# A change to a kernel

A Trainium2 kernel in raw Bass. Each change is traced through the code before it is run; then its result is given, and at the end why.

## The kernel

This version passes the check below. Parts that the changes do not touch are left out, as marked.

~~~python
from contextlib import ExitStack
import concourse.bass as bass
from concourse import mybir
F32 = mybir.dt.float32
I32 = mybir.dt.int32
BF16 = mybir.dt.bfloat16
ALU = mybir.AluOpType
ACT = mybir.ActivationFunctionType
AX = mybir.AxisListType
P = 128
SHIFTS = (0, -32, -16, -4, -1, 1, 4, 16, 32)
HALO = 32
BIG = 1e30
EPS = 1e-5
def decoder(nc, x, ctx_in, w_qkv, w_out, w_r, w_k, w_v, mu_r, mu_k, gate_w, value_w, gamma, beta,
            in_pat, proc_w, proc_v, out_w, out_pat, out, wave_d, wave_r, upto=99):
    B, L, D = x.shape
    TOK = B * L
    NT = TOK // P
    NG = 4
    G = TOK // NG
    TB = L // P
    S = ctx_in.shape[1]
    SB_ = S - P
    HEADS, HD, SEG, DIL, BLK = 16, 16, 512, 8, 64
    KEYS = SEG // DIL
    NPAIR = HEADS // 2
    NSH = len(SHIFTS)
    W = 64
    C = L // W
    SKEW = 2
    T = S + SKEW * (C - 1)
    NIN, NPROC, NOUT, DPV = in_pat.shape[0], proc_w.shape[0], out_w.shape[0], proc_v.shape[1]
    KIN, KPROC, KOUT = max(NIN // 8, 64), max(NPROC // 8, 32), max(NOUT // 8, 64)
    with ExitStack() as top:
        block_stack = ExitStack()
        def sb(stack, name, shape, dt=F32):
            return stack.enter_context(nc.sbuf_tensor(name, shape, dt))
        def sem(name):
            return top.enter_context(nc.semaphore(name))
        X = sb(top, "X", [P, NT, D])
        XT = [sb(top, f"XT{i}", [P, 2, TOK]) for i in range(2)]
        ident = sb(top, "ident", [P, P])
        ones = sb(top, "ones", [P, P])
        nhalf = sb(top, "nhalf", [P, 4])
        nhalves = sb(top, "nhalves", [P, P])
        aah = sb(top, "aah", [P, 3])
        bigt = sb(top, "bigt", [P, C * B * T * W // P // 16])
        res = sb(top, "res", [P, 2, 4, D])
# ... lines 50 to 96 left out
        VW = L + 2 * HALO
        gs = sb(mix_mem, "gs", [P, 4, G])
        pr = sb(mix_mem, "pr", [P, 4, G])
        Vh = sb(mix_mem, "Vh", [P, 2, B, VW])
        acc = sb(mix_mem, "acc", [P, 2, 2, G])
        y2 = sb(mix_mem, "y2", [P, 4, D])
        mix_mem.close()
        a_mem.close()
        b_mem = ExitStack()
        Rc = sb(b_mem, "Rc", [P, 3, L + 1])
        Rp = sb(b_mem, "Rp", [P, 3, L + 1])
        iota2 = sb(b_mem, "iota2", [P, L])
        iotaf = sb(b_mem, "iotaf", [1, 2 * L])
        Zi = sb(b_mem, "Zi", [P, 3, 2 * L], I32)
        zrow = sb(b_mem, "zrow", [1, B, S + 1])
        zcol = sb(b_mem, "zcol", [P, 4, 2])
        w_mem = ExitStack()
        Drow = sb(w_mem, "Drow", [P, 3, L])
        Dw = sb(w_mem, "Dw", [64, T, W])
        RING = 64
        Rw = sb(w_mem, "Rw", [64, RING, W + 1])
        TC = T // 4
        Mw = sb(w_mem, "Mw", [64, 2, W])
        w_mem.close()
        p_mem = ExitStack()
        tmpa = sb(p_mem, "tmpa", [P, L])
        tmpb = sb(p_mem, "tmpb", [P, L])
        Zf = sb(p_mem, "Zf", [P, L])
        Pm = sb(p_mem, "Pm", [P, 4, L])
        owT = sb(p_mem, "owT", [P, NOUT])
        pv = sb(p_mem, "pv", [P, NPROC // P, DPV])
        op = sb(p_mem, "op", [P, NOUT // P, D])
        pwt_a = sb(p_mem, "pwt_a", [P, 3, NIN])
        p_mem.close()
        b_mem.close()
# ... lines 132 to 137 left out
        before = sb(c_mem, "before", [P, P])
        after = sb(c_mem, "after", [P, P])
        ones_h = sb(c_mem, "ones_h", [P, P], BF16)
        row = sb(c_mem, "row", [P, B, NIN])
        row2 = sb(c_mem, "row2", [P, NPROC])
        krow = sb(c_mem, "krow", [P, NIN])
        CR = 4
# ... lines 145 to 159 left out
        PW = len(pwt)
        c_mem.close()
        PS = top.enter_context(nc.psum_tensor("PS", [P, 8, 512], F32))
        TP = [PS[:, i, :] for i in range(2)]
        M = [PS[:, 2 + i, :] for i in range(6)]
        ld_wq, ld_ws, ld_wg, ld_ctx, ld_vec = (sem(n) for n in ("ld_wq", "ld_ws", "ld_wg", "ld_ctx", "ld_vec"))
        ld_x = [sem(f"ld_x{g}") for g in range(NG)]
        consts = sem("consts")
        tp_done, tp_out = sem("tp_done"), sem("tp_out")
        dv = sem("dv")
        q_mm, q_sb, k_mm, k_sb, v_mm, v_sb = (sem(n) for n in ("q_mm", "q_sb", "k_mm", "k_sb", "v_mm", "v_sb"))
        s_mm, s_sub, w_exp, nd_mm, o_sb = (sem(n) for n in ("s_mm", "s_sub", "w_exp", "nd_mm", "o_sb"))
        par_ok = sem("par_ok")
        NL = range(1, 7)
        pm = [None] + [sem(f"pm{n}") for n in NL]
        rs = [None] + [sem(f"rs{n}") for n in NL]
        vr = [None] + [sem(f"vr{n}") for n in NL]
        sd = [None] + [sem(f"sd{n}") for n in NL]
        xo = [None] + [sem(f"xo{n}") for n in NL]
        iv, isd = sem("iv"), sem("isd")
        l_mm, l_mx, l_exp = sem("l_mm"), sem("l_mx"), sem("l_exp")
        mix_sb, r_mm, r_sb, kk_mm, kk_rel, kk_sb = (sem(n) for n in ("mix_sb", "r_mm", "r_sb", "kk_mm", "kk_rel", "kk_sb"))
        vv_mm, vv_sb, halo, g_mm, g_sig, g_mul, acc_sb, at_mm, at_rd = (
            sem(n) for n in ("vv_mm", "vv_sb", "halo", "g_mm", "g_sig", "g_mul", "acc_sb", "at_mm", "at_rd"))
        wt_half, k_free, c_zero, big_ok = sem("wt_half"), sem("k_free"), sem("c_zero"), sem("big_ok")
        sq_sb, ah_sb, d_mm, d_sq, d_rt, dw_fill, big_st = (
            sem(n) for n in ("sq_sb", "ah_sb", "d_mm", "d_sq", "d_rt", "dw_fill", "big_st"))
        dw_st = [sem(f"dw_st{b}") for b in range(B)]
        dw_ld = [sem(f"dw_ld{c}") for c in range(4)]
        w_init, w_min, w_row, w_edge = (sem(n) for n in ("w_init", "w_min", "w_row", "w_edge"))
        rw_st = [sem(f"rw_st{i}") for i in range(-(-T // 16))]
        rrA_ld, rrB_ld, pad_ok, z_ok, io_f, z_mm, p_ok = (
            sem(n) for n in ("rrA_ld", "rrB_ld", "pad_ok", "z_ok", "io_f", "z_mm", "p_ok"))
        chased = [sem(f"chased{b}") for b in range(B)]
        ld_ip, ld_ow, ld_pv, ld_op = sem("ld_ip"), sem("ld_ow"), sem("ld_pv"), sem("ld_op")
        ld_pw = [sem(f"ld_pw{i}") for i in range(6)]
        pw_used = sem("pw_used")
        ow_t, ow_sb, a_mm, a_gelu, m_ok, bc_mm, bc_out, row2_free, kept_ok = (
            sem(n) for n in ("ow_t", "ow_sb", "a_mm", "a_gelu", "m_ok", "bc_mm", "bc_out", "row2_free", "kept_ok"))
        cmp_ok, rank_mm, p_pre, p_act, c_ok, e_arg, e_ok, wt_ok, tot_mm, agg_ok, oa_mm, oa_act, kc_mm, ko_ok, f_mm = (
# ... lines 200 to 204 left out
        TP_E = TP_X1 + NT
# ... lines 206 to 208 left out
        TP_IP = TP_X4 + NT
        TP_X5 = TP_IP + NIN // P
        SIDE = [range(0, 4), range(4, 9), range(9, 14), range(14, 19), range(19, 24), range(24, 28), range(28, 32), range(0)]
        NP_ = NPROC // P
        NQ = NIN // P
        assert NOUT == NIN
        def items(g):
            return [("new", 4 * g + j) for j in range(4)] + [("old", h) for h in range(g)]
        ITEMS = [(g, it) for g in range(4) for it in items(g)]
        OPS = [4 if kind == "old" else 2 if q % 4 == 3 else 3 for _, (kind, q) in ITEMS]
        ROWS = ([("in", 0, g) for g in range(4)] + [("in", 1, g) for g in range(3)] + [("proc", 0, g) for g in range(2)]
                + [("in", 1, 3)] + [("out", 0, g) for g in range(4)] + [("proc", 1, g) for g in range(2)]
                + [("out", 1, g) for g in range(4)])
        BEHIND = {u: [] for u in range(B * NQ)}
# ... lines 223 to 227 left out
                todo = [("rank", b, i) for i, (g_, _) in enumerate(ITEMS) if g_ == g]
                for k in range(4):
                    part = todo[2 * k:2 * k + 2]
                    BEHIND.setdefault(4 * n + 6 + k, [])
                    BEHIND[4 * n + 6 + k] += part
        PROC_AT = 29
        STEP = 16
        STORES = {}
        for t0 in range(0, T, STEP):
            n = min(T, t0 + STEP) - t0
            STORES[t0] = 2 * B if (t0 + 1) % RING + n > RING else B
        def stored(eng, t):
            eng.wait_ge(rw_st[t // STEP], 16 * STORES[t // STEP * STEP])
        block = block_stack.enter_context(nc.Block())
        def rows(w):
            return w.rearrange("(r p) c -> p r c", p=P)
        @block.sync
        def _(sp):
# ... lines 246 to 248 left out
            for g in range(NG):
                sp.dma_start(X[:, 4 * g:4 * g + 4, :], xt[:, 4 * g:4 * g + 4, :]).then_inc(ld_x[g], 16)
            sp.wait_ge(c_zero, 1)
            for b in range(B):
                sp.dma_start(ctxA[b][:, :], ctx_in[b, 0:P, :]).then_inc(ld_ctx, 16)
                sp.dma_start(ctxB[b][0:SB_, :], ctx_in[b, P:S, :]).then_inc(ld_ctx, 16)
                sp.dma_start(ctxBB[32 * b:32 * b + SB_, :], ctx_in[b, P:S, :]).then_inc(ld_ctx, 16)
            for n, w in enumerate((w_out, w_r, w_k, w_v, value_w)):
                sp.dma_start(raws[:, 2 * n:2 * n + 2, :], rows(w)).then_inc(ld_ws, 16)
# ... lines 258 to 272 left out
            def skewed(dram, b, i0, n):
                return bass.AP(tensor=dram.tensor, offset=dram.offset + b * C * T * W + i0 * W,
                               ap=[[W, n], [(T + SKEW) * W, C], [1, W]])
            def chunks(ap):
                return ap.rearrange("p (c w) -> p c w", w=W)
# ... lines 278 to 294 left out
            for t0 in list(range(0, T, STEP)):
                t1 = min(T, t0 + STEP)
                sp.wait_ge(w_row, t1)
                for b in range(B):
# ... lines 299 to 302 left out
                    if n0 < t1 - t0:
                        sp.dma_start(wave_r[b * C:(b + 1) * C, t0 + n0:t1, :],
                                     Rw[32 * b + 1:32 * b + 1 + C, 0:t1 - t0 - n0, 1:W + 1]).then_inc(rw_st[t0 // STEP], 16)
                if t0 < tA <= t1:
                    for s0 in range(0, t1, STEP):
                        sp.wait_ge(rw_st[s0 // STEP], 16 * STORES[s0])
                    sp.wait_ge(pad_ok, 6)
                    for b in range(B):
                        sp.dma_start(chunks(Rc[:, b, 1:L + 1]), skewed(wave_r, b, 0, P)).then_inc(rrA_ld, 16)
                        sp.dma_start(chunks(Rp[1:P, b, 1:L + 1]), skewed(wave_r, b, 0, P - 1)).then_inc(rrA_ld, 16)
            for s0 in range(0, T, STEP):
                sp.wait_ge(rw_st[s0 // STEP], 16 * STORES[s0])
            for b in range(B):
                q0 = 32 * b
                sp.dma_start(chunks(Rc[q0:q0 + SB_, 2, 1:L + 1]), skewed(wave_r, b, P, SB_)).then_inc(rrB_ld, 16)
                sp.dma_start(chunks(Rp[q0:q0 + SB_, 2, 1:L + 1]), skewed(wave_r, b, P - 1, SB_)).then_inc(rrB_ld, 16)
            if upto <= 5:
                sp.wait_ge(xo[5], NT)
                sp.dma_start(ot, X[:, :, :]).then_inc(out_st, 16)
                sp.wait_ge(out_st, 16)
                return
            sp.dma_start(pv[:, :, :], rows(proc_v)).then_inc(ld_pv, 16)
            sp.dma_start(op[:, :, :], rows(out_pat)).then_inc(ld_op, 16)
            for n in range(B * NP_):
                if n == 3:
                    sp.wait_ge(pm[5], NT)
                if n >= PW:
                    sp.wait_ge(pw_used, n - PW + 1)
                sp.dma_start(pwt[n % PW], rows(proc_w)[:, n % NP_, :]).then_inc(ld_pw[n % PW], 16)
            for g in range(NG):
                sp.wait_ge(xo[6], 4 * g + 4)
                sp.dma_start(ot[:, 4 * g:4 * g + 4, :], X[:, 4 * g:4 * g + 4, :]).then_inc(out_st, 16)
            sp.wait_ge(out_st, 16 * NG)
        def walk_back(eng, copy, b):
            z = 2 * (L - 1)
            for i in range(S - 1, -1, -1):
                if i == S - 1:
                    eng.wait_ge(z_ok, 1)
                if i == P - 1:
                    eng.wait_ge(z_ok, 2 + b)
                q = i if i < P else 32 * b + i - P
                z = eng.value_load(Zi[q:q + 1, b if i < P else 2, bass.ds(z, 1)], min_val=0, max_val=2 * L - 1)
                copy(zrow[:, b, i:i + 1], iotaf[:, bass.ds(z, 1)]).then_inc(chased[b], 1)
        @block.gpsimd
        def _(pool):
            nc.gpsimd.memset(ctxBB[:, :], 0.0).then_inc(c_zero, 1)
            nc.gpsimd.memset(ident[:, :], 0.0).then_inc(consts, 1)
            nc.gpsimd.memset(ones[:, :], 1.0).then_inc(consts, 1)
            nc.gpsimd.memset(nhalf[:, :], -0.5).then_inc(consts, 1)
            nc.gpsimd.iota(pidx[:, :], pattern=[[0, 1]], base=0, channel_multiplier=1).then_inc(consts, 1)
            nc.gpsimd.memset(vbd[:, :, :, :, :], 0.0).then_inc(consts, 1)
            nc.gpsimd.memset(halves[:, :, :], 0.0).then_inc(consts, 1)
            pool.wait_ge(consts, 6)
            nc.gpsimd.affine_select(out=ident[:, :], in_=ident[:, :], compare_op=ALU.not_equal, fill=1.0, base=0,
                                    pattern=[[-1, P]], channel_multiplier=1).then_inc(consts, 1)
            for h in range(2):
                pool.wait_ge(consts, 7 + h)
                nc.gpsimd.memset(halves[64 * h:64 * h + 64, h, :], 1.0).then_inc(consts, 1)
            pool.wait_ge(consts, 9)
            nc.gpsimd.memset(nhalves[:, :], -0.5).then_inc(consts, 1)
            nc.gpsimd.memset(bigt[:, :], BIG).then_inc(big_ok, 1)
            def inv_std(seen, made, g):
                pool.wait_ge(seen, g + 1)
                nc.gpsimd.tensor_tensor(rstd[:, 4 * g:4 * g + 4], ve[:, 4 * g:4 * g + 4], nhalf[:, :], ALU.pow).then_inc(made, 1)
            for n in range(1, min(3, upto) + 1):
# ... lines 368 to 374 left out
            if upto < 5:
                return
            pool.wait_ge(xo[4], NT)
            for c in range(4):
                nc.gpsimd.memset(Dw[:, TC * c:TC * (c + 1), :], BIG).then_inc(dw_fill, 1)
            nc.gpsimd.memset(Rc[:, :, 0:1], BIG).then_inc(pad_ok, 1)
            nc.gpsimd.memset(Rp[:, :, 0:1], BIG).then_inc(pad_ok, 1)
            nc.gpsimd.memset(Rp[0:1, 0, 1:L + 1], BIG).then_inc(pad_ok, 1)
            nc.gpsimd.memset(Rp[0:1, 1, 1:L + 1], BIG).then_inc(pad_ok, 1)
            nc.gpsimd.memset(Rc[:, 2, 1:L + 1], BIG).then_inc(pad_ok, 1)
            nc.gpsimd.memset(Rp[:, 2, 1:L + 1], BIG).then_inc(pad_ok, 1)
            nc.gpsimd.memset(zcol[:, :, :], BIG).then_inc(pad_ok, 1)
            nc.gpsimd.iota(Zi[:, 2, 0:L], pattern=[[2, L]], base=0, channel_multiplier=0).then_inc(io_f, 1)
            nc.gpsimd.iota(Zi[0:1, 0, :], pattern=[[1, 2 * L]], base=0, channel_multiplier=0).then_inc(io_f, 1)
            nc.gpsimd.memset(zrow[:, :, S:S + 1], float(2 * (L - 1))).then_inc(io_f, 1)
            pool.wait_ge(io_f, 3)
            nc.gpsimd.tensor_copy(iota2[:, :], Zi[:, 2, 0:L]).then_inc(io_f, 1)
            nc.gpsimd.tensor_copy(iotaf[:, :], Zi[0:1, 0, :]).then_inc(io_f, 1)
            pool.wait_ge(io_f, 5)
            walk_back(pool, nc.gpsimd.tensor_copy, 1)
            for g in range(NG):
                inv_std(vr[5], sd[5], g)
            if upto < 6:
                return
            pool.wait_ge(pm[5], NT)
            nc.gpsimd.memset(before[:, :], 1.0).then_inc(c_ok, 1)
            nc.gpsimd.memset(after[:, :], 1.0).then_inc(c_ok, 1)
            nc.gpsimd.memset(ones_h[:, :], 1.0).then_inc(c_ok, 1)
            pool.wait_ge(c_ok, 3)
            nc.gpsimd.affine_select(out=before[:, :], in_=before[:, :], compare_op=ALU.is_gt, fill=0.0, base=0,
                                    pattern=[[-1, P]], channel_multiplier=1).then_inc(c_ok, 1)
            nc.gpsimd.affine_select(out=after[:, :], in_=after[:, :], compare_op=ALU.is_gt, fill=0.0, base=0,
                                    pattern=[[1, P]], channel_multiplier=-1).then_inc(c_ok, 1)
            for g in range(NG):
                inv_std(vr[6], sd[6], g)
        @block.scalar
        def _(act):
            def pair(i):
                return TP[i % 2][:, 0:2 * P].rearrange("p (k c) -> p k c", k=2)
            def tp_copy(i, dst, n=P):
                act.wait_ge(tp_done, i + 1)
                nc.scalar.copy(dst, pair(i)[:, :, 0:n]).then_inc(tp_out, 1)
            def x_copy(first, buf, t):
                tp_copy(first + t, XT[buf][:, :, P * t:P * t + P])
# ... lines 419 to 484 left out
            for g in range(NG + 1):
                if g < NG:
                    for t in range(4 * g, 4 * g + 4):
                        x_copy(TP_X4, 0, t)
                    act.wait_ge(tp_out, TP_X4 + 4 * g + 4)
                    for k in range(2):
                        nc.scalar.activation(XT[1][:, k, G * g:G * g + G], XT[0][:, k, G * g:G * g + G], ACT.Square).then_inc(sq_sb, 1)
                if g >= 1:
                    b, h = (g - 1) // 2, (g - 1) % 2
                    for r in range(2):
# ... lines 495 to 497 left out
                        dst = Drow[q0:q0 + n, k, G * h:G * h + G]
                        act.wait_ge(d_mm, u + 1)
                        nc.scalar.activation(dst, M[u % 4][q0:q0 + n, :], ACT.Relu, scale=-1.0, bias=aah[q0:q0 + n, k:k + 1]).then_inc(d_sq, 1)
                        act.wait_ge(d_sq, u + 1)
                        nc.scalar.activation(dst, dst, ACT.Sqrt, scale=2.0).then_inc(d_rt, 1)
            for r in range(NIN // P):
                tp_copy(TP_IP + r, ipT[:, :, P * r:P * r + P])
            act.wait_ge(io_f, 5)
            walk_back(act, nc.scalar.copy, 0)
            if upto < 6:
                return
            for t in range(TB):
                x_copy(TP_X5, 1, t)
            def row_copy(what):
                s = ROWS.index(what)
                kind, b, g = what
                act.wait_ge(bc_mm, s + 1)
                if kind == "out":
                    act.wait_ge(kept_ok, b + 1)
                if kind == "proc" and b:
                    act.wait_ge(row2_free, b)
                dst = row2[:, 512 * g:512 * g + 512] if kind == "proc" else row[:, b, 512 * g:512 * g + 512]
                nc.scalar.copy(dst, TP[0]).then_inc(bc_out, 1)
            def proc_gelu(b):
                act.wait_ge(p_pre, b + 1)
                nc.scalar.activation(pact[:, :], pacc[:, :], ACT.Gelu).then_inc(p_act, 1)
            def behind(job):
                if job[0] == "turn":
                    x_copy(TP_X5, 1, job[1])
                elif job[0] == "row":
                    row_copy(job[1])
            def proc_exp(b):
                act.wait_ge(e_arg, b + 1)
                nc.scalar.activation(pex[:, :], pact[:, :], ACT.Exp, bias=sc[:, 1:2]).then_inc(e_ok, 1)
            def out_gelu(b):
                act.wait_ge(oa_mm, b + 1)
                nc.scalar.activation(oact[:, b, :], TP[1][:, 16:16 + NQ], ACT.Gelu).then_inc(oa_act, 1)
# ... lines 535 to 558 left out
        def _(pe):
            def turn(i, lo, hi, n=P):
                if i >= 2:
                    pe.wait_ge(tp_out, i - 1)
                nc.tensor.transpose(TP[i % 2][0:lo.shape[1], 0:n], lo, ident[0:n, 0:n])
                nc.tensor.transpose(TP[i % 2][0:hi.shape[1], P:P + n], hi, ident[0:n, 0:n]).then_inc(tp_done, 1)
            def turn_tile(i, src, n=P):
                turn(i, src[:, 0:P], src[:, P:2 * P], n)
            def accumulate(dst, parts, sem_=None):
                for i, (a, b_) in enumerate(parts):
                    last = nc.tensor.matmul(dst, a, b_, start=i == 0, stop=i == len(parts) - 1)
                if sem_ is not None:
                    last.then_inc(sem_, 1)
# ... lines 572 to 642 left out
            def turn_x(first, n):
                for t in range(NT):
                    pe.wait_ge(xo[n], t + 1)
                    turn_tile(first + t, X[:, t, :])
# ... lines 647 to 705 left out
            def turn_mixed(g):
                pe.wait_ge(acc_sb, 2 * g + 2)
                pe.wait_ge(at_rd, 4 * g) if g else None
                for j in range(4):
                    for c in range(2):
                        c0 = 256 * (j % 2) + P * c
                        last = nc.tensor.transpose(M[4 + j // 2][:, c0:c0 + P], acc[:, g % 2, c, P * j:P * j + P], ident[:, :])
                    last.then_inc(at_mm, 1)
# ... lines 714 to 728 left out
            for g in range(NG + 1):
# ... lines 730 to 733 left out
                if g >= 1:
                    b, h = (g - 1) // 2, g - 1
                    pe.wait_ge(sq_sb, 2 * g)
                    for r in range(2):
                        u = 2 * (g - 1) + r
                        pe.wait_ge(*((d_sq, u - 3) if u >= 4 else (g_sig, NG * 2 * NSH)))
                        q0, n = (0, P) if r == 0 else (32 * b, SB_)
                        cols = slice(0, P) if r == 0 else slice(P, S)
# ... lines 742 to 748 left out
            pe.wait_ge(d_sq, 2 * NG)
            for k in range(4):
                for j in range(4):
                    last = nc.tensor.transpose(M[2 + k][:, P * j:P * j + P], owraw[:, 4 * k + j, :], ident[:, :])
                last.then_inc(ow_t, 1)
            for b in range(B):
                pe.wait_ge(chased[b], S)
                pe.wait_ge(io_f, 3)
                for n, (i0, cnt_) in enumerate(((0, P), (P, SB_))):
                    q0 = 0 if n == 0 else 32 * b
                    for e in range(2):
                        last = nc.tensor.matmul(M[b][q0:q0 + cnt_, 2 * n + e:2 * n + e + 1], zrow[:, b, i0 + e:i0 + e + cnt_],
                                                ones[0:1, 0:1], start=True, stop=True)
                last.then_inc(z_mm, 1)
            for t in range(NT):
                b, c0 = t // TB, P * (t % TB)
                pe.wait_ge(p_ok, 2 * b + 2)
                if t >= 4:
                    pe.wait_ge(rs[5], t - 3)
                else:
                    pe.wait_ge(ow_sb, 4)
                accumulate(M[2 + t % 4][:, 0:D], [(Pm[:, b, c0:c0 + P], ctxA[b][:, :]), (Pm[:, 2 + b, c0:c0 + P], ctxBB[:, :])], pm[5])
            if upto < 6:
                return
            def turn_x5(t):
                pe.wait_ge(xo[5], t + 1)
                turn_tile(TP_X5 + t, X[:, t, :])
# ... lines 776 to 819 left out
            def behind(job):
                if job[0] == "turn":
                    turn_x5(job[1])
                elif job[0] == "row":
                    make_row(job[1])
                else:
                    rank(job[1], job[2])
            def chosen(b):
                pe.wait_ge(wt_ok, b + 1)
                nc.tensor.matmul(TP[1][:, 0:NP_], ones[:, :], wt[:, :], start=True, stop=True)
                for r in range(NP_):
                    last = nc.tensor.matmul(TP[1][:, 8:9], pv[:, r, :], wt[:, r:r + 1], start=r == 0, stop=r == NP_ - 1)
                last.then_inc(tot_mm, 1)
            def out_product(b):
                pe.wait_ge(agg_ok, b + 1)
                for q in range(NQ):
                    last = nc.tensor.matmul(TP[1][:, 16 + q:17 + q], owT[:, P * q:P * q + P], agg[:, :], start=True, stop=True)
                last.then_inc(oa_mm, 1)
            def rank_group(c, g):
                for i, (g_, _) in enumerate(ITEMS):
                    if g_ == g:
                        rank(c, i)
            def kept_columns(b):
                pe.wait_ge(kept_ok, 2 + b + 1)
                pe.wait_ge(oa_act, 2)
                for q in range(NQ):
                    last = nc.tensor.transpose(TP[1][:, 32 + q:33 + q], krow[0:1, P * q:P * q + P], ident[0:1, 0:1])
                last.then_inc(kc_mm, 1)
            def output(b):
                pe.wait_ge(ko_ok, b + 1)
                for q in range(NQ):
                    a = kept[:, q:q + 1]
                    last = nc.tensor.matmul(M[b][:, 0:D], bass.AP(tensor=a.tensor, offset=a.offset, ap=[a.ap[0], [0, P]]),
                                            op[:, q, :], start=q == 0, stop=q == NQ - 1)
                last.then_inc(f_mm, 1)
# ... lines 855 to 897 left out
        def _(dve):
            steps = [0]
            def tick(ins):
                ins.then_inc(dv, 1)
                steps[0] += 1
            def settle(but=0):
                dve.wait_ge(dv, steps[0] - but)
            V = nc.vector
            def moments(src, seen, g):
                for j in range(4):
                    tick(V.bn_stats(stat[:, j, :], src(j)))
                settle()
                for j in range(4):
                    tick(V.bn_aggr(mv[:, 4 * g + j, :], stat[:, j, :]))
                settle()
                V.tensor_scalar(ve[:, 4 * g:4 * g + 4], mv[:, 4 * g:4 * g + 4, 1], EPS, None, ALU.add).then_inc(seen, 1)
            def norm(n, g, summed):
                if g >= 2:
                    dve.wait_ge(xo[n], 4 * g - 4)
                elif g == 0 and n >= 2:
                    dve.wait_ge(xo[n - 1], NT)
                for j in range(4):
                    summed(4 * g + j, res[:, g % 2, j, :]).then_inc(rs[n], 1)
                dve.wait_ge(rs[n], 4 * g + 4)
                moments(lambda j: res[:, g % 2, j, :], vr[n], g)
            def apply(n, g):
                dve.wait_ge(sd[n], g + 1)
                for j in range(4):
                    t = 4 * g + j
                    V.tensor_scalar(X[:, t, :], res[:, g % 2, j, :], mv[:, t, 0:1], rstd[:, t:t + 1],
                                    ALU.subtract, ALU.mult).then_inc(xo[n], 1)
            def plus_x(n):
                def summed(t, dst):
                    dve.wait_ge(pm[n], t + 1)
                    return V.tensor_tensor(dst, M[t % 4][:, 0:D], X[:, t, :], ALU.add)
                return summed
# ... lines 934 to 990 left out
                    def summed(s, dst):
                        dve.wait_ge(pm[2], s + 1)
                        tick(V.reciprocal(rsum[:, s:s + 1], ssum[:, s:s + 1]))
                        settle()
                        return V.scalar_tensor_tensor(out=dst, in0=M[s % 4][:, 0:D], scalar=rsum[:, s:s + 1], in1=X[:, s, :], op0=ALU.mult, op1=ALU.add)
# ... lines 996 to 1024 left out
            def gated(t, dst):
                dve.wait_ge(pm[3], t + 1)
                tick(V.tensor_tensor(dst, M[t % 4][:, 0:D], rgate[:, t, :], ALU.mult))
                settle()
                return V.tensor_tensor(dst, dst, X[:, t, :], ALU.add)
# ... lines 1030 to 1043 left out
            def halos(b):
                dve.wait_ge(vv_sb, 4 * b + 4)
                for c in range(2):
                    V.tensor_copy(Vh[:, c, b, 0:HALO], Vh[:, c, b, L:L + HALO]).then_inc(halo, 1)
                    V.tensor_copy(Vh[:, c, b, HALO + L:], Vh[:, c, b, HALO:2 * HALO]).then_inc(halo, 1)
                dve.wait_ge(halo, 4 * b + 4)
            def mixed_norm(g):
                dve.wait_ge(at_mm, 4 * g + 4)
                def at(j):
                    return M[4 + j // 2][:, 256 * (j % 2):256 * (j % 2) + 256]
# ... lines 1054 to 1094 left out
            for t in range(T):
# ... lines 1096 to 1098 left out
                if t >= 1:
                    dve.wait_ge(w_row, t)
                V.tensor_tensor(Mw[:, t % 2, :], Rw[:, prev, 0:W], Rw[:, prev, 1:W + 1], ALU.min).then_inc(w_min, 1)
                if t >= 1:
                    if t + 1 >= RING:
# ... lines 1104 to 1106 left out
                if t >= 2:
                    dve.wait_ge(w_edge, t - 1)
                if t >= RING:
                    stored(dve, t - RING)
                V.tensor_tensor_scan(Rw[:, cur, 1:W + 1], Mw[:, t % 2, :], Dw[:, t, :], Rw[:, cur, 0:1] if t else 0.0,
                                     ALU.min, ALU.add).then_inc(w_row, 1)
            dve.wait_ge(pad_ok, 7)
            dve.wait_ge(io_f, 5)
            dve.wait_ge(w_row, T)
            for n, k in enumerate((2, 0, 1)):
                dve.wait_ge(*((rrB_ld, 64) if k == 2 else (rrA_ld, 64)))
                tick(V.tensor_tensor(tmpa[:, :], Rp[:, k, 0:L], Rp[:, k, 1:L + 1], ALU.min))
                tick(V.tensor_tensor(tmpb[:, :], Rp[:, k, 0:L], Rp[:, k, 1:L + 1], ALU.is_le))
                settle()
                tick(V.tensor_tensor(tmpa[:, :], Rc[:, k, 0:L], tmpa[:, :], ALU.is_ge))
                tick(V.tensor_tensor(tmpb[:, :], iota2[:, :], tmpb[:, :], ALU.subtract))
                settle()
                tick(V.tensor_tensor(tmpa[:, :], tmpa[:, :], tmpb[:, :], ALU.mult))
                settle()
                if n:
                    dve.wait_ge(z_ok, n)
                tick(V.tensor_tensor_scan(Zf[:, :], tmpa[:, :], tmpa[:, :], 0.0, ALU.max, ALU.max))
                settle()
                zf = Zf[:, :]
                V.tensor_copy(Zi[:, k, :].rearrange("p (c e) -> p c e", e=2),
                              bass.AP(tensor=zf.tensor, offset=zf.offset, ap=[zf.ap[0], zf.ap[1], [0, 2]])).then_inc(z_ok, 1)
            def warped(t, dst):
                dve.wait_ge(pm[5], t + 1)
                return V.tensor_tensor(dst, M[2 + t % 4][:, 0:D], X[:, t, :], ALU.add)
            for k in range(4):
                dve.wait_ge(ow_t, k + 1)
                V.tensor_copy(owT[:, 512 * k:512 * k + 512], M[2 + k]).then_inc(ow_sb, 1)
            for b in range(B):
                dve.wait_ge(z_mm, b + 1)
                tick(V.tensor_copy(zcol[:, b, :], M[b][:, 0:2]))
                tick(V.tensor_copy(zcol[32 * b:32 * b + SB_, 2 + b, :], M[b][32 * b:32 * b + SB_, 2:4]))
                settle()
                for k in (b, 2 + b):
                    if b or k > 1:
                        dve.wait_ge(p_ok, 2 * b + (1 if k > 1 else 0))
                    tick(V.tensor_scalar(tmpa[:, :], iota2[:, :], zcol[:, k, 0:1], None, ALU.is_ge))
                    settle()
                    V.scalar_tensor_tensor(out=Pm[:, k, :], in0=iota2[:, :], scalar=zcol[:, k, 1:2], in1=tmpa[:, :],
                                           op0=ALU.is_le, op1=ALU.mult).then_inc(p_ok, 1)
            for g in range(NG):
                norm(5, g, warped)
# ... lines 1153 to 1176 left out
            def row_ready(what):
                dve.wait_ge(bc_out, ROWS.index(what) + 1)
            def inputs(b, g):
                mean(b, g)
                row_ready(("in", b, g))
                compare(mact[:, b, :], row[:, b, :], g)
            def mean(b, g):
                dve.wait_ge(a_gelu, 2 * (NQ * b + 4 * g + 4))
                m = mact[:, b, 4 * g:4 * g + 4]
                tick(V.tensor_tensor(m, acts[:, b, 4 * g:4 * g + 4, 0], acts[:, b, 4 * g:4 * g + 4, 1], ALU.add))
                settle()
                V.tensor_scalar(m, m, 1.0 / L, None, ALU.mult).then_inc(m_ok, 1)
                dve.wait_ge(m_ok, 4 * b + g + 1)
            def keep(c, b, n, K):
                dve.wait_ge(rank_mm, len(ITEMS) * (c + 1))
                V.scalar_tensor_tensor(out=krow[0:n, :], in0=PS[0:n, 4:8, :].rearrange("p a b -> p (a b)"), scalar=float(K),
                                       in1=row[0:n, b, :], op0=ALU.is_lt, op1=ALU.mult).then_inc(kept_ok, 1)
                dve.wait_ge(kept_ok, c + 1)
# ... lines 1195 to 1230 left out
            def weights(b):
                dve.wait_ge(e_ok, b + 1)
                V.tensor_tensor(wt[:, :], pex[:, :], msk[:, :], ALU.mult).then_inc(wt_ok, 1)
            def aggregate(b):
                dve.wait_ge(tot_mm, b + 1)
                tick(V.tensor_reduce(sc[:, 2:3], TP[1][:, 0:NP_], AX.X, ALU.add))
                settle()
                tick(V.reciprocal(sc[:, 2:3], sc[:, 2:3]))
                settle()
                V.tensor_scalar(agg[:, :], TP[1][:, 8:9], sc[:, 2:3], None, ALU.mult).then_inc(agg_ok, 1)
            def out_group(b, g):
                row_ready(("out", b, g))
                compare(oact[:, b, :], row[:, b, :], g)
            def out_kept(b):
                keep(2 + b, b, 1, KOUT)
                dve.wait_ge(kc_mm, b + 1)
                V.tensor_copy(kept[:, :], TP[1][:, 32:32 + NQ]).then_inc(ko_ok, 1)
            def last_norm(b, g):
                if g == 0:
                    dve.wait_ge(f_mm, b + 1)
                norm(6, 2 * b + g, lambda t, dst: V.tensor_tensor(dst, M[b][:, 0:D], X[:, t, :], ALU.add))
# ... lines 1252 to 1291 left out
_INS = ["x", "ctx_1024", "L0_attn_Wqkv", "L0_attn_Wout", "L0_ffn_W_r", "L0_ffn_W_k", "L0_ffn_W_v", "L0_ffn_mu_r",
        "L0_ffn_mu_k", "L1_attn_gate_W", "L1_attn_value_W", "L1_attn_gamma", "L1_attn_beta", "L1_ffn_input_patterns",
        "L1_ffn_process_input_weights", "L1_ffn_process_values", "L1_ffn_output_input_weights", "L1_ffn_output_patterns"]
def build(nc, arrays_of, upto=99):
    args = [nc.dram_tensor(f"in_{n}", a.shape, F32, kind="ExternalInput").ap() for n, a in arrays_of.items()]
    out = nc.dram_tensor("out_0", arrays_of["x"].shape, F32, kind="ExternalOutput").ap()
    T = arrays_of["ctx_1024"].shape[1] + 2 * (arrays_of["x"].shape[1] // 64 - 1)
    C = arrays_of["x"].shape[1] // 64
    wave = [nc.dram_tensor(n, (2 * C, T, 64), F32, kind="Internal").ap() for n in ("wave_d", "wave_r")]
    decoder(nc, *args, out, *wave, upto=upto)
def kernel(**inputs):
    import numpy as np
    from concourse import bacc
    from concourse.bass_utils import run_bass_kernel_spmd
    nc = bacc.Bacc("TRN2", target_bir_lowering=False, num_devices=1)
    arrays = {n: np.ascontiguousarray(inputs[n]) for n in _INS}
    build(nc, arrays)
    r = run_bass_kernel_spmd(nc, [{f"in_{n}": a for n, a in arrays.items()}], core_ids=[0])
    return r.results[0]["out_0"]
~~~

## The check

Each version is built for the chip and then run in the instruction-level simulator with its race detector on. The run must end, and the outputs must be finite and agree with the reference within bounds. A version can fail by a data race, a semaphore race, a deadlock, NaN or inf, wrong values, a read of memory that it has not written, or a refusal by the build. The simulator fills memory that was never written with NaN and refuses most reads of bytes that still belong to an earlier tile.

## Change 1, to the kernel above

~~~diff
--- before.py
+++ after.py
@@ -40,7 +40,8 @@
             return top.enter_context(nc.semaphore(name))
         X = sb(top, "X", [P, NT, D])
         XT = [sb(top, f"XT{i}", [P, 2, TOK]) for i in range(2)]
-        ident = sb(top, "ident", [P, P])
+        identx = sb(top, "identx", [P, P + 1])
+        ident = identx[:, 0:P]
         ones = sb(top, "ones", [P, P])
         nhalf = sb(top, "nhalf", [P, 4])
         nhalves = sb(top, "nhalves", [P, P])
@@ -103,13 +104,17 @@
         mix_mem.close()
         a_mem.close()
         b_mem = ExitStack()
-        Rc = sb(b_mem, "Rc", [P, 3, L + 1])
-        Rp = sb(b_mem, "Rp", [P, 3, L + 1])
+        RR = sb(b_mem, "RR", [P, 2, 3, L + 1])
+        Rc = RR[:, 0, :, :]
+        Rp = RR[:, 1, :, :]
+        Zs = sb(b_mem, "Zs", [P, 3, L + 1])
         iota2 = sb(b_mem, "iota2", [P, L])
         iotaf = sb(b_mem, "iotaf", [1, 2 * L])
-        Zi = sb(b_mem, "Zi", [P, 3, 2 * L], I32)
+        Zi = sb(b_mem, "Zi", [P, 3, L], I32)
         zrow = sb(b_mem, "zrow", [1, B, S + 1])
         zcol = sb(b_mem, "zcol", [P, 4, 2])
+        en = sb(b_mem, "en", [P, 3])
+        yz = sb(b_mem, "yz", [P, 3])
         w_mem = ExitStack()
         Drow = sb(w_mem, "Drow", [P, 3, L])
         Dw = sb(w_mem, "Dw", [64, T, W])
@@ -121,8 +126,8 @@
         p_mem = ExitStack()
         tmpa = sb(p_mem, "tmpa", [P, L])
         tmpb = sb(p_mem, "tmpb", [P, L])
-        Zf = sb(p_mem, "Zf", [P, L])
-        Pm = sb(p_mem, "Pm", [P, 4, L])
+        Zf = sb(p_mem, "Zf", [P, 3, L])
+        Pm = RR[:, :, :, :].rearrange("p a k l -> p (a k l)")[:, 0:4 * L].rearrange("p (k l) -> p k l", k=4)
         owT = sb(p_mem, "owT", [P, NOUT])
         pv = sb(p_mem, "pv", [P, NPROC // P, DPV])
         op = sb(p_mem, "op", [P, NOUT // P, D])
@@ -169,7 +174,6 @@
         dv = sem("dv")
         q_mm, q_sb, k_mm, k_sb, v_mm, v_sb = (sem(n) for n in ("q_mm", "q_sb", "k_mm", "k_sb", "v_mm", "v_sb"))
         s_mm, s_sub, w_exp, nd_mm, o_sb = (sem(n) for n in ("s_mm", "s_sub", "w_exp", "nd_mm", "o_sb"))
-        par_ok = sem("par_ok")
         NL = range(1, 7)
         pm = [None] + [sem(f"pm{n}") for n in NL]
         rs = [None] + [sem(f"rs{n}") for n in NL]
@@ -181,15 +185,17 @@
         mix_sb, r_mm, r_sb, kk_mm, kk_rel, kk_sb = (sem(n) for n in ("mix_sb", "r_mm", "r_sb", "kk_mm", "kk_rel", "kk_sb"))
         vv_mm, vv_sb, halo, g_mm, g_sig, g_mul, acc_sb, at_mm, at_rd = (
             sem(n) for n in ("vv_mm", "vv_sb", "halo", "g_mm", "g_sig", "g_mul", "acc_sb", "at_mm", "at_rd"))
-        wt_half, k_free, c_zero, big_ok = sem("wt_half"), sem("k_free"), sem("c_zero"), sem("big_ok")
+        wt_half, c_zero, big_ok = sem("wt_half"), sem("c_zero"), sem("big_ok")
         sq_sb, ah_sb, d_mm, d_sq, d_rt, dw_fill, big_st = (
             sem(n) for n in ("sq_sb", "ah_sb", "d_mm", "d_sq", "d_rt", "dw_fill", "big_st"))
         dw_st = [sem(f"dw_st{b}") for b in range(B)]
         dw_ld = [sem(f"dw_ld{c}") for c in range(4)]
         w_init, w_min, w_row, w_edge = (sem(n) for n in ("w_init", "w_min", "w_row", "w_edge"))
-        rw_st = [sem(f"rw_st{i}") for i in range(-(-T // 16))]
+        rw_st = [sem(f"rw_st{i}") for i in range(8)]
         rrA_ld, rrB_ld, pad_ok, z_ok, io_f, z_mm, p_ok = (
             sem(n) for n in ("rrA_ld", "rrB_ld", "pad_ok", "z_ok", "io_f", "z_mm", "p_ok"))
+        zf_ok, en_mm, y_ok = sem("zf_ok"), sem("en_mm"), sem("y_ok")
+        zs_ld = [sem(f"zs_ld{k}") for k in range(3)]
         chased = [sem(f"chased{b}") for b in range(B)]
         ld_ip, ld_ow, ld_pv, ld_op = sem("ld_ip"), sem("ld_ow"), sem("ld_pv"), sem("ld_op")
         ld_pw = [sem(f"ld_pw{i}") for i in range(6)]
@@ -231,7 +237,7 @@
                     BEHIND.setdefault(4 * n + 6 + k, [])
                     BEHIND[4 * n + 6 + k] += part
         PROC_AT = 29
-        STEP = 16
+        STEP = T // 8
         STORES = {}
         for t0 in range(0, T, STEP):
             n = min(T, t0 + STEP) - t0
@@ -321,6 +327,10 @@
                 sp.dma_start(ot, X[:, :, :]).then_inc(out_st, 16)
                 sp.wait_ge(out_st, 16)
                 return
+            for n, k in enumerate((0, 2, 1)):
+                sp.wait_ge(zf_ok, n + 1)
+                sp.wait_ge(pad_ok, 9)
+                sp.dma_start(Zs[1:P, k, 1:L + 1], Zf[0:P - 1, k, :]).then_inc(zs_ld[k], 16)
             sp.dma_start(pv[:, :, :], rows(proc_v)).then_inc(ld_pv, 16)
             sp.dma_start(op[:, :, :], rows(out_pat)).then_inc(ld_op, 16)
             for n in range(B * NP_):
@@ -334,19 +344,20 @@
                 sp.dma_start(ot[:, 4 * g:4 * g + 4, :], X[:, 4 * g:4 * g + 4, :]).then_inc(out_st, 16)
             sp.wait_ge(out_st, 16 * NG)
         def walk_back(eng, copy, b):
-            z = 2 * (L - 1)
-            for i in range(S - 1, -1, -1):
+            at = L - 1
+            for i in range(S - 1, -1, -2):
                 if i == S - 1:
                     eng.wait_ge(z_ok, 1)
                 if i == P - 1:
                     eng.wait_ge(z_ok, 2 + b)
                 q = i if i < P else 32 * b + i - P
-                z = eng.value_load(Zi[q:q + 1, b if i < P else 2, bass.ds(z, 1)], min_val=0, max_val=2 * L - 1)
-                copy(zrow[:, b, i:i + 1], iotaf[:, bass.ds(z, 1)]).then_inc(chased[b], 1)
+                z = eng.value_load(Zi[q:q + 1, b if i < P else 2, bass.ds(at, 1)], min_val=0, max_val=2 * (L - 1))
+                copy(zrow[:, b, i - 1:i], iotaf[:, bass.ds(z, 1)]).then_inc(chased[b], 1)
+                at = z // 2
         @block.gpsimd
         def _(pool):
             nc.gpsimd.memset(ctxBB[:, :], 0.0).then_inc(c_zero, 1)
-            nc.gpsimd.memset(ident[:, :], 0.0).then_inc(consts, 1)
+            nc.gpsimd.memset(identx[:, :], 0.0).then_inc(consts, 1)
             nc.gpsimd.memset(ones[:, :], 1.0).then_inc(consts, 1)
             nc.gpsimd.memset(nhalf[:, :], -0.5).then_inc(consts, 1)
             nc.gpsimd.iota(pidx[:, :], pattern=[[0, 1]], base=0, channel_multiplier=1).then_inc(consts, 1)
@@ -384,13 +395,16 @@
             nc.gpsimd.memset(Rc[:, 2, 1:L + 1], BIG).then_inc(pad_ok, 1)
             nc.gpsimd.memset(Rp[:, 2, 1:L + 1], BIG).then_inc(pad_ok, 1)
             nc.gpsimd.memset(zcol[:, :, :], BIG).then_inc(pad_ok, 1)
-            nc.gpsimd.iota(Zi[:, 2, 0:L], pattern=[[2, L]], base=0, channel_multiplier=0).then_inc(io_f, 1)
-            nc.gpsimd.iota(Zi[0:1, 0, :], pattern=[[1, 2 * L]], base=0, channel_multiplier=0).then_inc(io_f, 1)
+            nc.gpsimd.memset(Zs[:, :, 0:1], 0.0).then_inc(pad_ok, 1)
+            nc.gpsimd.memset(Zs[0:1, :, 1:L + 1], 0.0).then_inc(pad_ok, 1)
+            nc.gpsimd.iota(Zi[:, 2, :], pattern=[[2, L]], base=0, channel_multiplier=0).then_inc(io_f, 1)
+            nc.gpsimd.iota(Zi[0:1, 0:2, :], pattern=[[1, 2 * L]], base=0, channel_multiplier=0).then_inc(io_f, 1)
             nc.gpsimd.memset(zrow[:, :, S:S + 1], float(2 * (L - 1))).then_inc(io_f, 1)
-            pool.wait_ge(io_f, 3)
-            nc.gpsimd.tensor_copy(iota2[:, :], Zi[:, 2, 0:L]).then_inc(io_f, 1)
-            nc.gpsimd.tensor_copy(iotaf[:, :], Zi[0:1, 0, :]).then_inc(io_f, 1)
-            pool.wait_ge(io_f, 5)
+            nc.gpsimd.memset(zrow[:, :, 0:S], 0.0).then_inc(io_f, 1)
+            pool.wait_ge(io_f, 4)
+            nc.gpsimd.tensor_copy(iota2[:, :], Zi[:, 2, :]).then_inc(io_f, 1)
+            nc.gpsimd.tensor_copy(iotaf[:, :], Zi[0:1, 0:2, :].rearrange("p a b -> p (a b)")).then_inc(io_f, 1)
+            pool.wait_ge(io_f, 6)
             walk_back(pool, nc.gpsimd.tensor_copy, 1)
             for g in range(NG):
                 inv_std(vr[5], sd[5], g)
@@ -502,7 +516,7 @@
                         nc.scalar.activation(dst, dst, ACT.Sqrt, scale=2.0).then_inc(d_rt, 1)
             for r in range(NIN // P):
                 tp_copy(TP_IP + r, ipT[:, :, P * r:P * r + P])
-            act.wait_ge(io_f, 5)
+            act.wait_ge(io_f, 6)
             walk_back(act, nc.scalar.copy, 0)
             if upto < 6:
                 return
@@ -752,13 +766,22 @@
                     last = nc.tensor.transpose(M[2 + k][:, P * j:P * j + P], owraw[:, 4 * k + j, :], ident[:, :])
                 last.then_inc(ow_t, 1)
             for b in range(B):
-                pe.wait_ge(chased[b], S)
-                pe.wait_ge(io_f, 3)
-                for n, (i0, cnt_) in enumerate(((0, P), (P, SB_))):
-                    q0 = 0 if n == 0 else 32 * b
+                pe.wait_ge(chased[b], S // 2)
+                pe.wait_ge(io_f, 6)
+                pe.wait_ge(ow_sb, 4)
+                parts = ((0, 0, P, b), (32 * b, P, SB_, 2))
+                for n, (q0, i0, cnt_, _) in enumerate(parts):
+                    last = nc.tensor.matmul(M[b][q0:q0 + cnt_, n:n + 1], zrow[:, b, i0 + 1:i0 + 1 + cnt_], ones[0:1, 0:1],
+                                            start=True, stop=True)
+                last.then_inc(en_mm, 1)
+                pe.wait_ge(y_ok, 2 * b + 2)
+                for n, (q0, i0, cnt_, k) in enumerate(parts):
                     for e in range(2):
-                        last = nc.tensor.matmul(M[b][q0:q0 + cnt_, 2 * n + e:2 * n + e + 1], zrow[:, b, i0 + e:i0 + e + cnt_],
-                                                ones[0:1, 0:1], start=True, stop=True)
+                        c = 4 + 2 * n + e
+                        nc.tensor.matmul(M[b][q0:q0 + cnt_, c:c + 1], zrow[:, b, i0 + e:i0 + e + cnt_], ones[0:1, 0:1],
+                                         start=True, stop=False)
+                        last = nc.tensor.matmul(M[b][q0:q0 + cnt_, c:c + 1], identx[q0:q0 + cnt_, q0 + e:q0 + e + cnt_],
+                                                yz[q0:q0 + cnt_, k:k + 1], start=False, stop=True)
                 last.then_inc(z_mm, 1)
             for t in range(NT):
                 b, c0 = t // TB, P * (t % TB)
@@ -1110,26 +1133,38 @@
                     stored(dve, t - RING)
                 V.tensor_tensor_scan(Rw[:, cur, 1:W + 1], Mw[:, t % 2, :], Dw[:, t, :], Rw[:, cur, 0:1] if t else 0.0,
                                      ALU.min, ALU.add).then_inc(w_row, 1)
-            dve.wait_ge(pad_ok, 7)
-            dve.wait_ge(io_f, 5)
+            dve.wait_ge(pad_ok, 9)
+            dve.wait_ge(io_f, 6)
             dve.wait_ge(w_row, T)
+            for n, k in enumerate((0, 2, 1)):
+                dve.wait_ge(*((rrB_ld, 64) if k == 2 else (rrA_ld, 64)))
+                up, here = Rp[:, k, 0:L], Rc[:, k, 0:L]
+                tick(V.tensor_tensor(tmpa[:, :], up, Rp[:, k, 1:L + 1], ALU.min))
+                settle()
+                tick(V.tensor_tensor(up, up, Rp[:, k, 1:L + 1], ALU.is_gt))
+                tick(V.tensor_tensor(here, here, tmpa[:, :], ALU.is_ge))
+                settle(1)
+                if n:
+                    dve.wait_ge(zf_ok, n)
+                tick(V.scalar_tensor_tensor(out=tmpb[:, :], in0=up, scalar=-1.0, in1=iota2[:, :], op0=ALU.add, op1=ALU.add))
+                settle()
+                tick(V.tensor_tensor(tmpb[:, :], tmpb[:, :], here, ALU.mult))
+                settle()
+                V.tensor_tensor_scan(Zf[:, k, :], tmpb[:, :], tmpb[:, :], 0.0, ALU.max, ALU.max).then_inc(zf_ok, 1)
+            dve.wait_ge(zf_ok, 3)
             for n, k in enumerate((2, 0, 1)):
-                dve.wait_ge(*((rrB_ld, 64) if k == 2 else (rrA_ld, 64)))
-                tick(V.tensor_tensor(tmpa[:, :], Rp[:, k, 0:L], Rp[:, k, 1:L + 1], ALU.min))
-                tick(V.tensor_tensor(tmpb[:, :], Rp[:, k, 0:L], Rp[:, k, 1:L + 1], ALU.is_le))
-                settle()
-                tick(V.tensor_tensor(tmpa[:, :], Rc[:, k, 0:L], tmpa[:, :], ALU.is_ge))
-                tick(V.tensor_tensor(tmpb[:, :], iota2[:, :], tmpb[:, :], ALU.subtract))
-                settle()
-                tick(V.tensor_tensor(tmpa[:, :], tmpa[:, :], tmpb[:, :], ALU.mult))
-                settle()
+                dve.wait_ge(zs_ld[k], 16)
                 if n:
                     dve.wait_ge(z_ok, n)
-                tick(V.tensor_tensor_scan(Zf[:, :], tmpa[:, :], tmpa[:, :], 0.0, ALU.max, ALU.max))
-                settle()
-                zf = Zf[:, :]
-                V.tensor_copy(Zi[:, k, :].rearrange("p (c e) -> p c e", e=2),
-                              bass.AP(tensor=zf.tensor, offset=zf.offset, ap=[zf.ap[0], zf.ap[1], [0, 2]])).then_inc(z_ok, 1)
+                up, here = Rp[:, k, 0:L], Rc[:, k, 0:L]
+                tick(V.scalar_tensor_tensor(out=tmpa[:, :], in0=up, scalar=4.0 * L, in1=Zs[:, k, 0:L], op0=ALU.mult, op1=ALU.add))
+                settle()
+                tick(V.tensor_tensor(tmpb[:, :], tmpa[:, :], Zs[:, k, 1:L + 1], ALU.min))
+                settle()
+                tick(V.tensor_tensor(tmpa[:, :], tmpb[:, :], here, ALU.mult))
+                settle()
+                V.tensor_tensor_scan(Zi[:, k, :], tmpa[:, :], tmpa[:, :], 0.0, ALU.max, ALU.max).then_inc(z_ok, 1)
+            dve.wait_ge(z_ok, 3)
             def warped(t, dst):
                 dve.wait_ge(pm[5], t + 1)
                 return V.tensor_tensor(dst, M[2 + t % 4][:, 0:D], X[:, t, :], ALU.add)
@@ -1137,9 +1172,21 @@
                 dve.wait_ge(ow_t, k + 1)
                 V.tensor_copy(owT[:, 512 * k:512 * k + 512], M[2 + k]).then_inc(ow_sb, 1)
             for b in range(B):
+                dve.wait_ge(en_mm, b + 1)
+                parts = ((0, P, b, tmpa), (32 * b, 32 * b + SB_, 2, tmpb))
+                for n, (q0, q1, k, _) in enumerate(parts):
+                    tick(V.tensor_copy(en[q0:q1, k:k + 1], M[b][q0:q1, n:n + 1]))
+                settle()
+                for q0, q1, k, tmp in parts:
+                    tick(V.scalar_tensor_tensor(out=tmp[q0:q1, :], in0=iota2[q0:q1, :], scalar=en[q0:q1, k:k + 1], in1=Zf[q0:q1, k, :],
+                                                op0=ALU.is_le, op1=ALU.mult))
+                settle()
+                for q0, q1, k, tmp in parts:
+                    V.tensor_reduce(yz[q0:q1, k:k + 1], tmp[q0:q1, :], AX.X, ALU.max).then_inc(y_ok, 1)
+                dve.wait_ge(y_ok, 2 * b + 2)
                 dve.wait_ge(z_mm, b + 1)
-                tick(V.tensor_copy(zcol[:, b, :], M[b][:, 0:2]))
-                tick(V.tensor_copy(zcol[32 * b:32 * b + SB_, 2 + b, :], M[b][32 * b:32 * b + SB_, 2:4]))
+                tick(V.tensor_copy(zcol[:, b, :], M[b][:, 4:6]))
+                tick(V.tensor_copy(zcol[32 * b:32 * b + SB_, 2 + b, :], M[b][32 * b:32 * b + SB_, 6:8]))
                 settle()
                 for k in (b, 2 + b):
                     if b or k > 1:
~~~

### Trace

1. Hunks in order.
- `identx` [P, P+1]; `ident` becomes a view of it.
- `RR` [P,2,3,L+1] holds `Rc` and `Rp`; new `Zs`, `en`, `yz`; `Zi` halves to [P,3,L].
- `Zf` becomes [P,3,L]; `Pm` becomes a view of the first 4L elements of `RR`.
- Semaphores: `par_ok` and `k_free` go; `rw_st` is 8 long; `zf_ok`, `en_mm`, `y_ok`, three `zs_ld` arrive.
- `STEP = T // 8`.
- Sync: three `Zs` loads before `pv`.
- `walk_back` goes two rows per trip.
- Pool: memset of `identx`, two `Zs` pads, `Zi` iotas reshaped, `zrow` zeroed, `io_f` totals 6.
- ACT waits `io_f` 6.
- PE: `en` products, then `identx` accumulation into M[b] columns 4 to 7.
- DVE: two passes building `Zf` and `Zi`, then `en`, `yz`, `zcol`.

2. Sizes. Sixteen tiles of 128 rows give TOK = 2048, L = 1024, C = 16, T = S + 30. `TC = T // 4` filled in four chunks needs T % 4 = 0. Does `rw_st` of length 8 suffice? With T % 8 = 0 there are exactly 8 groups; with T % 8 = 4 there would be a ninth and an index error. S is not printed. The removals (2 plus the `rw_st` savings) against 6 additions balance exactly if the old length was 12, so T in 177..192; SB_ <= 32 (rows 32b) limits T to 190. The candidates are then 180, 184 and 188; T = 184 (S = 154, STEP = 23) fits, and that value is used below. This is inference, not proof.

3. Ring with STEP 23. DVE at t = 64 runs `stored(dve, 0)`, group 0, which sync stores after `w_row` 23. At t = 183, row 119 lies in group 5 (115..137), stored after `w_row` 138. No cycle. `STORES` recomputes wraps from STEP; the split lines are partly left out, but `n0` serves any n below RING.

4. Jump values, pass one. `up` = (diag > above), `here` = (left >= min), `tmpb = up - 1 + 2c`, equal to the old `iota2 - (diag <= above)`. Does the in-place `up` write damage its shifted input? Element j+1 is read as in1 at step j and as in0 at j+1 before being overwritten; fp32 `tensor_tensor` runs at 1x, so an ascending stream is safe. `settle(1)` leaves only the `here` write outstanding, and the next instruction does not read `here`; the following `settle()` covers it. `tmpb` is rewritten only after `zf_ok` n, and `tmpa` after its reader settled.

5. Pass two. `Zs[p, 1+c]` is `Zf[p-1, c]`. `tmpa = up*4L + Zs[c]`, that is `Zf_prev[c-1]` plus 4096 if above was chosen; the min with `Zf_prev[c]` selects the right one because `Zf` is non-decreasing. Times `here`, max scan: the jump over two rows. At n >= 1 `z_ok` n precedes the `tmpa` rewrite. `Zs` is waited by `zs_ld[k]` 16, one DMA each. The pads come under `pad_ok` 9: seven old increments plus two.

6. Row 128 (q = 32b in plane 2) has the wrong predecessor: `Zs[32, 2]` comes from `Zf[31, 2]`. Is it used? The walk visits i = 153, 151, ..., 129, 127, ..., 1, all odd. Row 129 uses `Zf[32b]`, correct; row 128 is never loaded. i = 127 is hit, so `eng.wait_ge(z_ok, 2 + b)` fires; order (2, 0, 1) gives z_ok 2 for plane 0 and 3 for plane 1.

7. Walk indices. First `at` = 1023; z <= 2046, `at = z // 2` <= 1023 inside `Zi`; `iotaf` has 2048 entries. Writes go to `zrow[152]`, ..., `zrow[0]`, 77 increments = `S // 2`, what PE awaits. Odd entries stay 0 from `memset(zrow[:, :, 0:S])`; entry S holds 2046. Both walkers wait `io_f` 6, so the memset precedes them. `io_f` 4 covers two iotas and two memsets before the copies.

8. Iota into `Zi[0:1, 0:2, :]` has a one-dim pattern of 2048 for a two-dim output of 2048 contiguous elements. The counts agree; whether the builder wants equal ranks is not shown. The scan writing int32 holds integers up to 2046 exactly in fp32; the Trainium skill does not forbid an int32 destination there.

9. `en`: column n receives `zrow[i+1]`. For odd i it is the true end; for even i it is 0. `yz = max((2c <= en) * Zf)` is `Zf` at the end column for odd i, and `Zf[.., 0]` = 0 for even i (column 0 gives 0, or -1 clipped by the scan's 0.0). So `zrow + yz` completes every entry. For e = 1, `identx[q0:q0+cnt, q0+1:q0+1+cnt]` gives yz[m+1]; m = 127 uses column 128, which the full `identx` memset zeroes, and `zrow[128]` is even and known. For S-1, `zrow[154]` = 2046. `zcol` therefore matches the old pairs.

10. PSUM. M[0] and M[1] are banks 2 and 3, free after `d_sq` 8. The `en` groups are single products. Columns 4 to 7 start only after `y_ok` 2b+2, hence after DVE's `en` copies. Each start/accumulate pair closes before the next start clears bits in the bank, and data persists. One doubt: for b = 1, part 1, the pair uses row partitions 0 and 32, different row tiles into one bank and quadrant. The Trainium skill's PSUM page says row tiles of one tiling mode may collide on silicon, with silently wrong sums at 1-2 columns. The two products are in issue order on PE, and a simulator executing them in order adds correctly; whether its checker flags this cannot be read here.

11. `tmpa` at b = 1: the `en` product overwrites it, while its last reader, `Pm[:, 2, :]` of b = 0, increments `p_ok` 2, not waited at this place. Between them come two ticked `en` copies and `settle()`. DVE is strict FIFO, so those completions follow that reader's; the overwrite is ordered if completion is taken in queue order, as `settle(but)` also assumes. The remaining uses wait `y_ok` and `p_ok`.

12. Memory. `Pm` covers `Rc` and part of `Rp`; DVE waits `z_ok` 3 first, and all loads were awaited. Pool's `before` memset waits `pm[5]` 16, after PE read `Pm`. `b_mem` is near neutral (Zs +12 KiB, Zi -12 KiB); ahead of `owT` the p tensors shrink from 28 to 20 KiB, so `owT`, `pv`, `op`, `pwt_a` sit about 8 KiB lower. Whether `c_mem` tensors reach them depends on left-out lines. Against the older `w_mem`, sync writes `pv` after `zf_ok` 3, which follows `w_row` T, and DVE writes `owT` later still.

13. Deadlock. PE waits `ow_sb` 4 and `chased`; DVE supplies `ow_sb` after `z_ok` 3, from `ow_t` already issued by PE. DVE waits `en_mm`, PE then waits `y_ok`, DVE then waits `z_mm`: alternating, no cycle. Sync's new waits come after the rr loads that DVE needs.

14. Weighing. No certain fault appears. Remaining risks: `c_mem` against the lowered `owT`, the row-tile accumulation for b = 1, builder acceptance of the reshaped iota. The riskiest new access is `tmpa` at b = 1, closed by the `settle()` after the `en` copies. The forecast is a pass.

Verdict before the run: it passes the check (chance of passing: 71 in 100).

### Result

The version failed with a data race.

~~~text
PsumBankConflict: PSUM bank conflict (core 0): PE WRITE(PS) and the earlier PE WRITE(PS) both use PSUM bank 3, partitions 32-63, and nothing orders them: the earlier instruction is PE instruction #865 and engine PE is only synchronized with PE instructions through #860. PSUM collision: two Tensor Engine matmuls from different row tiles (stationary operands at SBUF partitions 0 and 32, tiling mode 32x32) write the same PSUM bank quadrant (partitions 32-57 and 32-57) without ordering. The PE array runs different row tiles of one tiling mode concurrently; on trn2 this is NRT error 1004 (PSUM_COLLISION) at 4 or more fp32 columns per matmul and silently wrong sums at 1-2 columns.
Prior Instruction I-6214 :  PE Matmult out=[dt.float32@PS_set+132614:[[4096, 26], [1, 1]]] in=[dt.float32@ones_set:[[128, 1], [1, 1]], dt.float32@zrow_set+283:[[310, 1], [1, 26]]] start_tensor_calc=True stop_tensor_calc=False tile_size=(32, 32) tile_position=(0, 32) 
Current Instruction I-6215 :  PE Matmult out=[dt.float32@PS_set+132614:[[4096, 26], [1, 1]]] in=[dt.float32@yz_set+98:[[3, 26], [1, 1]], dt.float32@identx_set+4160:[[129, 26], [1, 26]]] start_tensor_calc=False stop_tensor_calc=True tile_size=(32, 32) tile_position=(32, 32) 
~~~

## Trying a fix

Step 10 found it. For b = 1, part 1, I-6214 has `zrow` on row tile 0 and I-6215 has `yz` on row tile 32, both in bank 3. Each handover needs a completion wait, including the one back to `zrow` for the next `e`.

~~~diff
--- before.py
+++ after.py
@@ -779,8 +779,13 @@
                     for e in range(2):
                         c = 4 + 2 * n + e
+                        done = 8 * b + 4 * n + 2 * e + 1
+                        pe.wait_ge(en_mm, done)
                         nc.tensor.matmul(M[b][q0:q0 + cnt_, c:c + 1], zrow[:, b, i0 + e:i0 + e + cnt_], ones[0:1, 0:1],
-                                         start=True, stop=False)
+                                         start=True, stop=False).then_inc(en_mm, 1)
+                        pe.wait_ge(en_mm, done + 1)
                         last = nc.tensor.matmul(M[b][q0:q0 + cnt_, c:c + 1], identx[q0:q0 + cnt_, q0 + e:q0 + e + cnt_],
                                                 yz[q0:q0 + cnt_, k:k + 1], start=False, stop=True)
+                        if c < 7:
+                            last.then_inc(en_mm, 1)
                 last.then_inc(z_mm, 1)
             for t in range(NT):
@@ -1173,5 +1178,5 @@
                 V.tensor_copy(owT[:, 512 * k:512 * k + 512], M[2 + k]).then_inc(ow_sb, 1)
             for b in range(B):
-                dve.wait_ge(en_mm, b + 1)
+                dve.wait_ge(en_mm, 8 * b + 1)
                 parts = ((0, P, b, tmpa), (32 * b, 32 * b + SB_, 2, tmpb))
                 for n, (q0, q1, k, _) in enumerate(parts):
~~~

Every product into columns 4 to 7 now waits for the one before it, so no two row tiles write bank 3 together. `en_mm` gains seven increments per `b`, eight in all, hence DVE's 8b + 1; the added ones follow DVE's wait through `y_ok`. No semaphore is added and no cycle forms, because PE waits only on its own issued products. Hidden faults remain possible: `tmpa` at b = 1, and left-out `c_mem` tensors under the lowered `owT`. Chance of passing: 80 in 100.

The patched version passed the check.

The run bears out that the missing order was the fault; it was not made on a chip. The waits cure it and add more order than needed: the message names one tiling mode at b = 1, part 1, yet the waits also cover b = 0 and part 0. Waits in b = 1, part 1 alone are another way to mend it, which was not run. No run tested the handover back to `zrow` alone.

## Why change 1 failed

The rule is in the Trainium skill's PSUM page and in the message alike: different row tiles of one tiling mode may not write one bank quadrant at the same time, and software has to order them. Before the change every product of this loop, then into columns 0 to 3, took `zrow` and `ones[0:1, 0:1]`, both at partition 0, so there was a single row tile and queue order was enough. A chip would be harmed: one fp32 column is in the range of silently wrong sums.

The trace in hindsight. Step 10 went wrong. It found the pair and even the risk of wrong sums, then let go with "The two products are in issue order on PE, and a simulator executing them in order adds correctly". Software must synchronize such tiles, and the code prints no wait between the two products; that sufficed to forecast a failure. Step 14 listed it only as a remaining risk, and was wrong that "No certain fault appears" and that `tmpa` at b = 1 was the riskiest new access.

Step 11 holds: the ticked `en` copies follow the reader of `tmpa` on one in-order engine, and `settle()` waits for them. The patched version keeps those lines and passes.

Step 2 guessed S = 154. The message's `zrow` stride of 310 equals B(S + 1) with B = 2, and 26 rows give SB_ = 26, which confirms it; with the step's C = 16, T = 184 follows.

Step 14's other doubts, `owT` against `c_mem` and the iota, concern lines that the patched version keeps, and it passes.

To carry over. When two matmuls write one PSUM bank quadrant, whether or not one accumulates onto the other, compare the start partitions of their stationary operands: different row tiles of one tiling mode into one PSUM bank quadrant need a wait or an explicit drain between them even on one engine.
